# A change to a kernel

A Trainium2 kernel in raw Bass. Each change is traced through the code before it is run; then its result is given, and at the end why.

## The inputs

From the reference program:

~~~python
kernel_name = 'mk_gnn_resnorm_d4_gnn_r8_47b7a5'
~~~

The reference program's inputs, by name, type and shape:

~~~text
x: float32 [12500, 64]
src: int32 [412500]
dst: int32 [412500]
edge_attr_32: float32 [412500, 32]
edge_type_64: int32 [412500]
edge_weight1: float32 [412500, 1]
L0_gnn_basis: float32 [64, 64, 64]
L0_gnn_comp: float32 [64, 64]
L0_gnn_bias: float32 [64]
L0_gnn_res_w: float32 [64, 64]
L0_gnn_res_b: float32 [64]
L0_gnn_gamma: float32 [64]
L0_gnn_beta: float32 [64]
L1_gnn_W1: float32 [64, 128]
L1_gnn_b1: float32 [128]
L1_gnn_W2: float32 [128, 64]
L1_gnn_b2: float32 [64]
L2_gnn_mW1: float32 [160, 128]
L2_gnn_mb1: float32 [128]
L2_gnn_mW2: float32 [128, 64]
L2_gnn_mb2: float32 [64]
L2_gnn_uW1: float32 [128, 128]
L2_gnn_ub1: float32 [128]
L2_gnn_uW2: float32 [128, 64]
L2_gnn_ub2: float32 [64]
~~~

## The kernel

This version passes the check below. Parts that the changes do not touch are left out, as marked.

~~~python
import numpy as np
import concourse.bass as bass
from concourse import mybir
from contextlib import ExitStack
F32 = mybir.dt.float32
I32 = mybir.dt.int32
BF16 = mybir.dt.bfloat16
ALU = mybir.AluOpType
ACT = mybir.ActivationFunctionType
AX = mybir.AxisListType
N = 12500
E = 412500
P = 128
NT = 98
NP = NT * P
LAST = N - (NT - 1) * P
K = 26
EB = K * P
NB = 124
NR = 64
NQ = 7
ACCW = NP + P
NPAD = NB * EB - E
FAR = 1 << 20
GRP = [(g * 4, min(4, NT - g * 4)) for g in range((NT + 3) // 4)]
EPS = 1e-5
def build(nc, x, xT, meta, dstp, wgt, efT, base, ident, iota, basis, compT, l0v, res_wT,
          W1, l1b1, W2, l1b2, mW1, mb1, mW2, mb2, uW1, ub1, uW2, ub2, out):
    ctx = ExitStack()
    with ctx:
# ... lines 31 to 43 left out
        basei = sb("basei", [P, NB + 1], I32)
        basef = sb("basef", [P, NB + 1])
        X = sb("X", [P, NT * 64])
        Z = sb("Z", [P, NT * 65])
        deg = sb("deg", [P, NT])
        flagi = sb("flagi", [1, 1], I32)
        pcol = sb("pcol", [P, 1])
        dinv = sb("dinv", [P, NT])
        st1 = sb("st1", [P, NT])
        st2 = sb("st2", [P, NT])
        acc = sb("acc", [P, ACCW])
# ... lines 55 to 58 left out
        big = sb("big", [P, 4 * K * P])
        G = [big[:, j * K * P:(j + 1) * K * P] for j in range(2)]
        OH = [big[:, (j + 2) * K * P:(j + 3) * K * P] for j in range(2)]
        mt = [sb(f"mt{j}", [P, 3 * K], I32) for j in range(2)]
        wg = [sb(f"wg{j}", [P, K]) for j in range(2)]
        ix = [sb(f"ix{j}", [P, K], I32) for j in range(2)]
        rel = [sb(f"rel{j}", [P, K]) for j in range(2)]
# ... lines 66 to 69 left out
        B3 = [big[:, NT * 64 * q:NT * 64 * (q + 1)].rearrange("p (t f) -> p t f", f=64) for q in range(2)]
        def bc_f(v, t=NT, f=64):
            return v.unsqueeze(2).to_broadcast([P, t, f])
        def bc_t(v, t, f):
            return v.unsqueeze(1).to_broadcast([P, t, f])
# ... lines 75 to 79 left out
        def edge_phase(body):
            names = ["sa", "sb", "st", "sv", "su", "sn", "sz", "sl", "sq", "sr", "sx", "sw", "sk",
                     "m0", "m1", "acc", "ix", "pool", "rel", "oh", "mul", "pe",
# ... lines 83 to 95 left out
        def chain(eng, sem):
            n = [0]
            def link(ins):
                n[0] += 1
                ins.then_inc(sem, 1)
                eng.wait_ge(sem, n[0])
            return link
        def vec(i, n=64):
            return vb[:, i * 128:i * 128 + n]
        V_BIAS, V_RESB, V_GAM, V_BET, V_B1, V_B2, V_MB1, V_MB2, V_UB2 = range(9)
        def setup(sm, block, s):
            bas = big[0:64, 0:8192].rearrange("b (i o) -> b o i", o=64)
            cT = OH[1][0:64, 0:64]
            @block.sync
            def _(e):
                for h in range(2):
                    e.dma_start(big[0:64, 4096 * h:4096 * (h + 1)], basis).then_inc(sm["w"], 16)
                loads = [(pcol[:, :], iota[0:1, :].rearrange("a b -> b a")), (X[:, :], x), (idt[:, :], ident),
                         (io[:, :], iota), (basei[:, :], base.to_broadcast([P, NB + 1]))]
                for d, sr in loads:
                    e.dma_start(d, sr).then_inc(sm["l"], 16)
                e.wait_ge(sm["l"], 16 * len(loads))
                e.sem_inc(sm["go"], 1)
            @block.scalar
            def _(e):
                e.dma_start(cT, compT).then_inc(sm["w"], 16)
                loads = [(vec(i), l0v[i:i + 1, :].to_broadcast([P, 64])) for i in range(4)]
                loads += [(vec(V_B1, 128), l1b1.to_broadcast([P, 128])), (vec(V_B2), l1b2.to_broadcast([P, 64])),
                          (vec(V_MB1, 128), mb1.to_broadcast([P, 128])), (vec(V_MB2), mb2.to_broadcast([P, 64])),
                          (vec(V_UB2), ub2.to_broadcast([P, 64]))]
                for d, sr in loads:
                    e.dma_start(d, sr).then_inc(sm["v"], 16)
                e.wait_ge(sm["v"], 16 * len(loads))
            @block.tensor
            def _(e):
                e.wait_ge(sm["w"], 48)
                for o in range(64):
                    nc.tensor.matmul(PS[o // 8][:, (o % 8) * 64:(o % 8) * 64 + 64],
                                     bas[:, o, :], cT, start=True, stop=True)
            @block.vector
            def _(e):
                nc.vector.memset(ones[:, :], 1.0)
                e.wait_ge(sm["go"], 1)
                nc.vector.tensor_copy(basef[:, :], basei[:, :])
        phase(["w", "l", "go", "v"], setup)
        def ytab(sm, block, s):
            def loc(name, shape, dt=F32):
                return s.enter_context(nc.sbuf_tensor(name, shape, dt))
            xt = [loc(f"xt{q}", [P, 4 * P]) for q in range(2)]
            xr = loc("xr", [P, 4 * P])
            xh = loc("xh", [P, 4 * P], BF16)
            xA = [loc(f"xA{q}", [P, 4 * P], BF16) for q in range(2)]
            xB = [loc(f"xB{q}", [P, 4 * P], BF16) for q in range(2)]
            R = [loc(f"R{q}", [P, 4096], BF16) for q in range(3)]
            st = [OH[0], G[0], OH[1], G[1]]
            Wt = [big[:, c * 512:(c + 1) * 512].rearrange("p (r o) -> p r o", o=8) for c in range(8)]
            R3 = [R[q][:, :].rearrange("p (r o) -> p r o", o=64) for q in range(3)]
            da = acc[:, 0:NB * K]
            di = acc[:, NB * K:2 * NB * K].bitcast(I32)
            cnt = st1[:, 0:1]
            H = 2048
            LO, HI = slice(0, 64), slice(64, P)
            def wps(c):
                return PS[c][:, :].rearrange("p (o r) -> p r o", r=64)
            def store(e, t):
                for h in range(2):
                    u = 2 * t + h
                    e.wait_ge(sm["cv"], 2 * (u + 1))
                    e.wait_ge(sm["ca"], 2 * (u + 1))
                    e.dma_start(Yd[t * P:(t + 1) * P, h * H:(h + 1) * H], st[u % 4][:, 0:H]).then_inc(sm[f"y{u % 4}"], 16)
            @block.sync
            def _(e):
                def load(g):
                    t0, n = GRP[g]
                    if g >= 2:
                        e.wait_ge(sm["sp"], 7 * (g - 1))
                    for h in (LO, HI):
                        e.dma_start(xt[g % 2][h, 0:n * P], xT[:, t0 * P:(t0 + n) * P]).then_inc(sm[f"x{g % 2}"], 16)
                load(0)
                load(1)
                e.dma_start(di, dstp).then_inc(sm["d"], 16)
                for t in range(NT):
                    if t % 4 == 2 and t // 4 + 2 < len(GRP):
                        load(t // 4 + 2)
                    store(e, t)
                for u in range(4):
                    e.wait_ge(sm[f"y{u}"], 16 * len(range(u, 2 * NT, 4)))
# ... lines 183 to 188 stand in the diff
                    if g >= 2:
                        e.wait_ge(sm["m"], 8 * (GRP[g - 2][0] + 4))
                    v = xt[g % 2]
                    link(nc.gpsimd.tensor_copy(xA[g % 2][LO, a], v[LO, a]))
                    link(nc.gpsimd.tensor_copy(xB[g % 2][LO, a], v[LO, a]))
                    link(nc.gpsimd.tensor_copy(xh[HI, a], v[HI, a]))
                    link(nc.gpsimd.tensor_tensor(xr[HI, a], v[HI, a], xh[HI, a], ALU.subtract))
# ... lines 196 to 210 stand in the diff
                for t in range(NT):
                    e.wait_ge(sm["sp"], 7 * (t // 4 + 1))
                    q, a = (t // 4) % 2, slice((t % 4) * P, (t % 4 + 1) * P)
                    for c in range(8):
                        if t:
                            e.wait_ge(sm["cv" if c % 2 == 0 else "ca"], 4 * (t - 1) + c // 2 + 1)
                        o = slice(c * 512, (c + 1) * 512)
                        nc.tensor.matmul(PS[c][:, :], xA[q][:, a], R[0][:, o], start=True, stop=False)
                        nc.tensor.matmul(PS[c][:, :], xA[q][:, a], R[1][:, o], start=False, stop=False)
# ... lines 220 to 229 stand in the diff
                            e.wait_ge(sm[f"y{u % 4}"], 16 * (u // 4))
                        e.wait_ge(sm["m"], 8 * t + c + 1)
                        copy(st[u % 4][:, (c % 4) * 512:(c % 4) * 512 + 512], PS[c][:, :]).then_inc(sm[sem], 1)
            @block.vector
            def _(e):
                for c in range(9):
                    if c < 8:
                        e.wait_ge(sm["w0"], c + 1)
                        nc.vector.tensor_tensor(Wt[c], wps(c), R3[0][:, :, 8 * c:8 * c + 8],
                                                ALU.subtract).then_inc(sm["w1"], 1)
                    if c:
                        o = slice(8 * c - 8, 8 * c)
                        e.wait_ge(sm["w2"], c)
# ... lines 243 to 255 stand in the diff
                    if c < 8:
                        nc.scalar.activation(R3[0][:, :, 8 * c:8 * c + 8], wps(c), ACT.Copy).then_inc(sm["w0"], 1)
                    if 1 <= c < 9:
                        e.wait_ge(sm["w1"], c)
                        nc.scalar.activation(R3[1][:, :, 8 * c - 8:8 * c], Wt[c - 1], ACT.Copy).then_inc(sm["w2"], 1)
# ... lines 261 to 267 stand in the diff
            def body(sm, block, s):
                gv = [G[j][:, 0:K * F].rearrange("p (k f) -> p k f", f=F) for j in range(2)]
                oh = [OH[j][:, :].rearrange("p (k n) -> p k n", n=P) for j in range(2)]
                def sync(e):
                    def load(b, j):
                        e.dma_start(mt[j][:, :], meta[b]).then_inc(sm[f"m{j}"], 16)
                        if typed:
                            e.dma_start(wg[j][:, :], wgt[b]).then_inc(sm[f"m{j}"], 16)
                    load(0, 0)
                    with e.Fori(0, NB // 2, 1) as i:
                        for j in range(2):
                            e.wait_ge(sm["acc"], 2 * i + j + 2)
                            load(2 * i + j + 1, 1 - j)
                    for j in range(2):
                        e.wait_ge(sm[f"m{j}"], (32 if typed else 16) * (NB // 2 + 1 - j))
                def gpsimd(e):
                    with e.Fori(0, NB // 2, 1) as i:
                        for j in range(2):
                            e.wait_ge(sm["acc"], 2 * i + j + 1)
                            if typed:
                                e.wait_ge(sm["ix"], 2 * i + j + 1)
                            else:
                                e.wait_ge(sm[f"m{j}"], 16 * i + 16)
                            e.sem_inc(sm["pool"], 1)
                            idx = ix[j] if typed else mt[j]
                            for k in range(K):
                                e.indirect_dma_start(
                                    gv[j][:, k, 0:64], None, table,
                                    bass.IndirectOffsetOnAxis(ap=idx[:, k:k + 1], axis=0)).then_inc(sm[f"g{j}"], 16)
                def vector(e):
                    e.sem_inc(sm["acc"], 2)
                    def prep(b, j, n):
                        e.wait_ge(sm[f"m{j}"], (32 if typed else 16) * n)
                        if typed:
                            nc.vector.scalar_tensor_tensor(out=ix[j][:, :], in0=mt[j][:, 0:K], scalar=float(NR),
                                                           in1=mt[j][:, 2 * K:3 * K], op0=ALU.mult,
                                                           op1=ALU.add).then_inc(sm["ix"], 1)
                        nc.vector.tensor_scalar(rel[j][:, :], mt[j][:, K:2 * K], basef[:, bass.ds(b, 1)], None,
                                                ALU.subtract).then_inc(sm["rel"], 1)
                        e.wait_ge(sm["rel"], b + 1)
                        nc.vector.tensor_tensor(oh[j], bc_t(io[:, :], K, P), bc_f(rel[j][:, :], K, P),
                                                ALU.is_equal).then_inc(sm["oh"], 1)
                    if typed:
                        for j in range(2):
                            nc.vector.memset(gv[j][:, :, 64:65], 1.0)
                    prep(0, 0, 1)
                    with e.Fori(0, NB // 2, 1) as i:
                        for j in range(2):
                            b = 2 * i + j
                            prep(b + 1, 1 - j, i + 1 + j)
                            if typed:
                                e.wait_ge(sm[f"g{j}"], 16 * K * i + 16 * K)
                                nc.vector.tensor_tensor(gv[j][:, :, 0:64], gv[j][:, :, 0:64],
                                                        bc_f(wg[j][:, :], K, 64), ALU.mult).then_inc(sm["mul"], 1)
                            at = e.value_load(basei[0:1, bass.ds(b, 1)], min_val=0, max_val=N - 1)
                            e.wait_ge(sm["pe"], b + 1)
                            e.wait_ge(sm["acc"], b + 2)
                            dst = acc[0:F, bass.ds(at, P)]
                            nc.vector.tensor_tensor(dst, dst, PS[j][0:F, 0:P], ALU.add).then_inc(sm["acc"], 1)
                def tensor(e):
                    with e.Fori(0, NB // 2, 1) as i:
                        for j in range(2):
                            e.wait_ge(sm["oh"], 2 * i + j + 1)
                            if typed:
                                e.wait_ge(sm["mul"], 2 * i + j + 1)
                            else:
                                e.wait_ge(sm[f"g{j}"], 16 * K * i + 16 * K)
                            e.wait_ge(sm["acc"], 2 * i + j + 1)
                            for k in range(K):
                                last = nc.tensor.matmul(PS[j][0:F, 0:P], gv[j][:, k, :], oh[j][:, k, :],
                                                        start=(k == 0), stop=(k == K - 1))
                            last.then_inc(sm["pe"], 1)
                choose(sm, block, {"sync": sync, "gpsimd": gpsimd, "vector": vector, "tensor": tensor},
                       general(sm, table, typed, False))
            edge_phase(body)
        def choose(sm, block, fast, slow):
            engines = {"sync": block.sync, "gpsimd": block.gpsimd, "vector": block.vector,
                       "tensor": block.tensor, "scalar": block.scalar}
            for name in engines:
                def run(e, name=name):
                    v = e.value_load(flagi[0:1, 0:1], min_val=0, max_val=NB * EB)
# ... lines 349 to 355 left out
        def general(sm, table, typed, wide):
# ... lines 357 to 365 left out
            def chunks(e, f):
                with e.Fori(0, NB, 1) as b:
                    with e.Fori(0, K, 1) as k:
                        f(b, k, b * K + k)
            def tiles(e, f):
                with e.Fori(0, NT, 1) as t:
                    f(t)
            def sync(e):
# ... lines 374 to 378 left out
                else:
                    e.sem_inc(sm["sw"], 16)
                def f(b, k, c):
                    e.wait_ge(sm["sk"], c + 1)
                    e.dma_start(mI, meta[b].rearrange("p (s k) -> p s k", k=K)[:, :, bass.ds(k, 1)],
# ... lines 384 to 387 left out
                e.wait_ge(sm["sk"], NB * K + 1)
# ... lines 389 to 391 left out
                tiles(e, g)
                e.wait_ge(sm["sl"], NT * 16)
            def gpsimd(e):
                e.sem_inc(sm["sk"], 1)
                e.wait_ge(sm["sw"], 16 * 5)
                e.wait_ge(sm["sx"], 1)
                def f(b, k, c):
                    e.wait_ge(sm["sb"], c + 1)
                    e.sem_inc(sm["sq"], 1)
# ... lines 401 to 406 left out
                    e.sem_inc(sm["sq"], 1)
                    e.indirect_dma_start(Ad, bass.IndirectOffsetOnAxis(ap=iO, axis=0), new, None).then_inc(sm["sc"], 16)
                    e.wait_ge(sm["sc"], c * 16 + 16)
                    e.sem_inc(sm["sk"], 1)
                chunks(e, f)
            def tensor(e):
                def f(b, k, c):
# ... lines 414 to 420 left out
                    else:
                        e.wait_ge(sm["sg"], c * 16 + 16)
                        e.wait_ge(sm["sr"], c * L + L)
# ... lines 424 to 430 left out
                tiles(e, g)
            def vector(e):
                ready = chain(e, sm["sz"])
# ... lines 434 to 438 left out
                e.sem_inc(sm["sx"], 1)
                def f(b, k, c):
                    n = [0]
                    def link(ins):
                        n[0] += 1
                        ins.then_inc(sm["sr"], 1)
                        e.wait_ge(sm["sr"], c * L + n[0])
                    e.wait_ge(sm["sa"], c * 48 + 48)
                    if typed:
                        nc.vector.scalar_tensor_tensor(out=iS, in0=mI[:, 0:1], scalar=float(NR), in1=mI[:, 2:3],
                                                       op0=ALU.mult, op1=ALU.add)
# ... lines 450 to 453 left out
                    nc.vector.tensor_copy(dB, dF.to_broadcast([P, P])).then_inc(sm["sb"], 1)
                    e.wait_ge(sm["st"], c + 1)
                    link(nc.vector.tensor_scalar(S, PS[0][:, 0:P], dF, None, ALU.is_equal))
                    link(nc.vector.tensor_tensor(tmp, S, LT, ALU.mult))
                    link(nc.vector.tensor_reduce(cN, tmp, AX.X, ALU.add))
                    link(nc.vector.tensor_scalar(cN, cN, 0.0, None, ALU.is_gt))
                    link(nc.vector.scalar_tensor_tensor(out=oF, in0=pcol[:, :], scalar=float(NP), in1=dF,
                                                        op0=ALU.add, op1=ALU.subtract))
                    link(nc.vector.tensor_tensor(oF, oF, cN, ALU.mult))
# ... lines 463 to 469 left out
                    elif typed:
                        nc.vector.tensor_scalar(msg[:, 0:64], msg[:, 0:64], wS, None, ALU.mult).then_inc(sm["sv"], 1)
# ... lines 472 to 475 left out
                def g(t):
                    e.wait_ge(sm["st"], t + (NB * K + 1))
                    dst = acc[0:F, bass.ds(t * P, P)]
                    nc.vector.tensor_tensor(dst, dst, PS[3][0:F, 0:P], ALU.add).then_inc(sm["sx"], 1)
                tiles(e, g)
            return {"sync": sync, "gpsimd": gpsimd, "tensor": tensor, "vector": vector}
        PT = 14
        NPC = NT // PT
        PC = [slice(p * PT, (p + 1) * PT) for p in range(NPC)]
        ON_POOL = 2
        def ln_vector(e, link, sm, src, d, sq, pre=None):
            def step(p):
                if p < NPC:
# ... lines 489 to 492 left out
                    nc.vector.scalar_tensor_tensor(out=d[:, c, :], in0=bc_f(st1[:, c], PT), scalar=-1.0 / 64,
                                                   in1=src[:, c, :], op0=ALU.mult, op1=ALU.add).then_inc(sm["ld"], 1)
# ... lines 495 to 497 left out
                if p == NPC:
                    nc.vector.tensor_scalar(st2[:, :], st2[:, :], 1.0 / 64, EPS, ALU.mult, ALU.add).then_inc(sm["v"], 1)
# ... lines 500 to 506 left out
        def dense0(sm, block, s):
# ... lines 508 to 524 left out
            def _(e):
                nc.gpsimd.tensor_tensor(x3, x3, bc_t(vec(V_BET), NT, 64), ALU.add).then_inc(sm["xb"], 1)
                e.wait_ge(sm["dr"], 1)
                for p in range(NPC - ON_POOL, NPC):
                    nc.gpsimd.tensor_tensor(z3[:, PC[p], :], B3[1][:, PC[p], :], bc_f(dr[:, PC[p]], PT),
                                            ALU.mult).then_inc(sm["tp"], 1)
                for p in range(NPC):
                    last = nc.gpsimd.tensor_tensor(x3[:, PC[p], :], B3[1][:, PC[p], :], bc_f(st2[:, PC[p]], PT), ALU.mult)
                last.then_inc(sm["xb"], 1)
            @block.tensor
            def _(e):
                e.wait_ge(sm["w"], 32)
                e.wait_ge(sm["one"], 1)
                def stat(t0, n, src, bank, first, last):
                    full = n - 1 if t0 + n == NT else n
                    ins = nc.tensor.matmul(PS[bank][:, 0:full * 64], ones[:, :], src[:, t0:t0 + full, :],
                                           start=first, stop=last and full == n)
                    if full < n:
                        ins = nc.tensor.matmul(PS[bank][:, full * 64:n * 64], ones[0:LAST, :], src[0:LAST, NT - 1, :],
                                               start=first, stop=last)
                    return ins
                for g, (t0, n) in enumerate(GRP):
# ... lines 547 to 550 left out
                    for t in range(n):
                        nc.tensor.transpose(PS[PA[g % 3]][:, t * P:t * P + 65],
                                            acc[0:65, (t0 + t) * P:(t0 + t + 1) * P], idt[0:65, 0:65])
# ... lines 554 to 571 left out
            def _(e):
                link = chain(e, sm["d"])
                nc.vector.memset(xt[64:65, :, :], 1.0).then_inc(sm["one"], 1)
                for g, (t0, n) in enumerate(GRP):
# ... lines 576 to 579 left out
                    nc.vector.tensor_copy(deg[:, t0:t0 + n].unsqueeze(2), a[:, :, 64:65])
# ... lines 581 to 587 left out
                link(nc.vector.tensor_scalar(bn[0], bn[0], 1.0 / N, None, ALU.mult))
                for p in range(NPC):
                    nc.vector.tensor_tensor(z3[:, PC[p], :], z3[:, PC[p], :], bc_t(bn[0], PT, 64),
                                            ALU.subtract).then_inc(sm["bd"], 1)
# ... lines 592 to 595 left out
                nc.vector.tensor_scalar(bn[1], bn[1], 1.0 / N, EPS, ALU.mult, ALU.add).then_inc(sm["v"], 1)
                e.wait_ge(sm["r"], 1)
                link(nc.vector.reciprocal(bn[1], bn[1]))
                link(nc.vector.tensor_tensor(bn[1], bn[1], vec(V_GAM), ALU.mult))
                e.wait_ge(sm["xb"], 1)
                def pre(p):
                    c = PC[p]
                    link(nc.vector.tensor_tensor(z3[:, c, :], z3[:, c, :], bc_t(bn[1], PT, 64), ALU.mult))
# ... lines 604 to 609 left out
                nc.vector.tensor_tensor(dr, st2[:, :], dinv[:, :], ALU.mult).then_inc(sm["dr"], 1)
                e.wait_ge(sm["dr"], 1)
                nc.vector.tensor_copy(z65[:, :, 64:65], dg1.unsqueeze(2))
                for p in range(NPC - ON_POOL):
                    nc.vector.tensor_tensor(z3[:, PC[p], :], B3[1][:, PC[p], :], bc_f(dr[:, PC[p]], PT),
                                            ALU.mult).then_inc(sm["tv"], 1)
                nc.vector.memset(acc[0:64, NP:ACCW], 0.0)
# ... lines 617 to 653 left out
        def acc_copies(e, sm, F):
            for g, (t0, n) in enumerate(GRP):
                e.wait_ge(sm["at"], g + 1)
                nc.scalar.activation(acc[0:F, t0 * P:(t0 + n) * P], PS[6 + g % 2][0:F, 0:n * P],
                                     ACT.Copy).then_inc(sm["ac"], 1)
        def dense1(sm, block, s):
            hT = [OH[1][:, 512 * q:512 * q + 512] for q in range(2)]
            d2 = OH[0][:, 0:NT]
            NG = len(GRP)
            def back(e, g):
                t0, n = GRP[g]
                e.wait_ge(sm["t"], g + 1)
                nc.vector.tensor_copy(acc[0:64, t0 * P:(t0 + n) * P], PS[4 + g % 2][0:64, 0:n * P]).then_inc(sm["c"], 1)
# ... lines 667 to 680 left out
            def _(e):
                e.wait_ge(sm["w"], 48)
                def first(g):
# ... lines 684 to 686 left out
                    nc.tensor.matmul(PS[g % 2][:, 0:n * P], wA[0:65, 0:128], acc[0:65, t0 * P:(t0 + n) * P],
# ... lines 688 to 710 left out
            def _(e):
                link = chain(e, sm["a"])
                link(nc.vector.tensor_tensor(d2, dinv[:, :], dinv[:, :], ALU.mult))
                for g, (t0, n) in enumerate(GRP):
                    e.wait_ge(sm["q"], g + 1)
                    r = PS[2 + g % 2][:, 0:n * 64].rearrange("p (t f) -> p t f", f=64)
                    nc.vector.tensor_tensor(z3[:, t0:t0 + n, :], r, bc_f(d2[:, t0:t0 + n], n, 64),
                                            ALU.mult).then_inc(sm["z"], 1)
# ... lines 719 to 729 left out
            def _(e):
                nc.gpsimd.memset(acc[0:64, NP:ACCW], 0.0)
        def dense1b(sm, block, s):
            xT2 = [wB[:, :], wC[:, :]]
            pq = [G[0][:, 1024 * q:1024 * q + 1024].rearrange("p (t f) -> p t f", f=256) for q in range(3)]
            sq3 = big[:, 3200:3200 + NT * 64].rearrange("p (t f) -> p t f", f=64)
# ... lines 736 to 753 left out
            def _(e):
                for g, (t0, n) in enumerate(GRP):
                    if g >= 2:
                        e.wait_ge(sm["ev"], g - 1)
                    for t in range(n):
                        last = nc.tensor.transpose(PS[g % 2][:, t * P:t * P + 64], acc[0:64, (t0 + t) * P:(t0 + t + 1) * P],
# ... lines 760 to 786 left out
            def _(e):
                link = chain(e, sm["d"])
                for v in (OH[1][:, 3000:3000 + P], wA[64:128, :], wB[64:128, :], wC[64:128, :]):
                    nc.vector.memset(v, 0.0).then_inc(sm["zq"], 1)
                for g, (t0, n) in enumerate(GRP):
                    e.wait_ge(sm["pe"], g + 1)
                    a = PS[g % 2][:, 0:n * P].rearrange("p (t f) -> p t f", f=P)[:, :, 0:64]
                    nc.vector.tensor_tensor(z3[:, t0:t0 + n, :], a, bc_f(dinv[:, t0:t0 + n], n, 64),
                                            ALU.mult).then_inc(sm["ev"], 1)
# ... lines 796 to 804 left out
                e.sem_inc(sm["dr"], 1)
                for p in range(NPC - ON_POOL):
                    nc.vector.tensor_tensor(x3[:, PC[p], :], z3[:, PC[p], :], bc_f(st2[:, PC[p]], PT),
                                            ALU.mult).then_inc(sm["tv"], 1)
# ... lines 809 to 816 left out
            def _(e):
                nc.gpsimd.tensor_tensor(x3, x3, bc_t(vec(V_B2), NT, 64), ALU.add).then_inc(sm["xb"], 1)
                e.wait_ge(sm["dr"], 1)
                e.wait_ge(sm["ev"], NG)
                for p in range(NPC - ON_POOL, NPC):
                    nc.gpsimd.tensor_tensor(x3[:, PC[p], :], z3[:, PC[p], :], bc_f(st2[:, PC[p]], PT),
                                            ALU.mult).then_inc(sm["tp"], 1)
                nc.gpsimd.memset(acc[:, :], 0.0)
            @block.scalar
            def _(e):
# ... lines 827 to 829 left out
                def xcopy(g):
# ... lines 831 to 834 left out
                    nc.scalar.activation(xT2[g % 2][0:64, 0:n * P], PS[g % 2][0:64, 0:n * P], ACT.Copy).then_inc(sm["xc"], 1)
                xcopy(0)
                for g, (t0, n) in enumerate(GRP):
# ... lines 838 to 843 left out
                    nc.scalar.activation(pq[g % 3][:, 0:n, 0:128], b, ACT.Copy).then_inc(sm["ep"], 1)
        def wide(sm, block, s):
# ... lines 846 to 851 left out
            CH = [list(range(4 * q, min(4 * q + 4, K))) for q in range(NQ)]
            EFL = [(32 * (q % 4), 4 * q, 4 * (q // 4), len(CH[q])) for q in range(NQ)]
            FW = 16 * (NQ + 1)
            def sync(e):
# ... lines 856 to 865 left out
                with e.Fori(0, NB // 2, 1) as i:
                    for j in range(2):
                        e.wait_ge(sm["acc"], 2 * i + j + 2)
                        load(2 * i + j + 1, 1 - j)
                for j in range(2):
                    e.wait_ge(sm[f"m{j}"], 16 * (NB // 2 + 1 - j))
                    e.wait_ge(sm[f"f{j}"], FW * (NB // 2 + 1 - j))
            def gpsimd(e):
                with e.Fori(0, NB // 2, 1) as i:
                    for j in range(2):
                        e.wait_ge(sm["acc"], 2 * i + j + 1)
                        e.wait_ge(sm[f"m{j}"], 16 * i + 16)
                        e.sem_inc(sm["pool"], 1)
                        for k in range(K):
# ... lines 880 to 882 left out
            def vector(e):
                e.sem_inc(sm["acc"], 2)
                def prep(b, j, n):
                    e.wait_ge(sm[f"m{j}"], 16 * n)
                    nc.vector.tensor_scalar(rel[j][:, :], mt[j][:, K:2 * K], basef[:, bass.ds(b, 1)], None,
                                            ALU.subtract).then_inc(sm["rel"], 1)
                    e.wait_ge(sm["rel"], b + 1)
                    nc.vector.tensor_tensor(oh[j], bc_t(io[:, :], K, P), bc_f(rel[j][:, :], K, P),
                                            ALU.is_equal).then_inc(sm["oh"], 1)
                prep(0, 0, 1)
                with e.Fori(0, NB // 2, 1) as i:
                    for j in range(2):
                        b = 2 * i + j
                        prep(b + 1, 1 - j, i + 1 + j)
                        e.wait_ge(sm[f"g{j}"], 16 * K * i + 16 * K)
# ... lines 898 to 906 left out
                        e.wait_ge(sm["acc"], b + 2)
                        dst = acc[:, bass.ds(at, P)]
                        nc.vector.tensor_tensor(dst, dst, PS[4 + j][:, 0:P], ALU.add).then_inc(sm["acc"], 1)
            def scalar(e):
                with e.Fori(0, NB // 2, 1) as i:
                    for j in range(2):
                        b = 2 * i + j
                        def tr(q):
# ... lines 915 to 918 left out
                            nc.scalar.activation(oT[:, q % 2, 0:n], PS[q % 2][:, 0:n], ACT.Copy).then_inc(sm["oT"], 1)
# ... lines 920 to 926 left out
            def tensor(e):
                e.wait_ge(sm["w"], 64)
                with e.Fori(0, NB // 2, 1) as i:
                    for j in range(2):
# ... lines 931 to 935 left out
                        def agg(q):
                            e.wait_ge(sm["hd"], NQ * b + q + 1)
                            for c, k in enumerate(CH[q]):
                                last = nc.tensor.matmul(PS[4 + j][:, 0:P], hid[:, q % 3, c * P:(c + 1) * P], oh[j][:, k, :],
                                                        start=(k == 0), stop=(k == K - 1))
# ... lines 941 to 943 left out
                        e.wait_ge(sm["acc"], b + 1)
# ... lines 945 to 964 left out
        def dense2(sm, block, s):
# ... lines 966 to 972 left out
            xu, sq3 = B3[0], acc[:, 0:NT * 64].rearrange("p (t f) -> p t f", f=64)
# ... lines 974 to 977 left out
            def _(e):
                for d, sr in ((mW, mW2), (wA[:, 0:128], uW1), (u2, uW2), (ubc, ub1)):
                    e.dma_start(d, sr).then_inc(sm["w"], 16)
# ... lines 981 to 985 left out
            def _(e):
                e.wait_ge(sm["w"], 64)
                def first(g):
# ... lines 989 to 991 left out
                    for t in range(n):
                        last = nc.tensor.matmul(PS[g % 2][:, t * 64:t * 64 + 64], acc[:, (t0 + t) * P:(t0 + t + 1) * P],
# ... lines 994 to 1024 left out
            def _(e):
                for g, (t0, n) in enumerate(GRP):
# ... lines 1027 to 1029 left out
                    nc.gpsimd.tensor_tensor(c[:, 0:n, 64:128], bc_f(deg[:, t0:t0 + n], n, 64),
                                            bc_t(vec(V_MB2), n, 64), ALU.mult)
# ... lines 1032 to 1035 left out
                for p in range(NPC - ON_POOL, NPC):
                    nc.gpsimd.tensor_tensor(x3[:, PC[p], :], z3[:, PC[p], :], bc_f(st2[:, PC[p]], PT),
                                            ALU.mult).then_inc(sm["tp"], 1)
            @block.vector
            def _(e):
                link = chain(e, sm["d"])
# ... lines 1042 to 1066 left out
                link(nc.vector.tensor_scalar(st1[:, :], st2[:, :], EPS, None, ALU.subtract))
                e.sem_inc(sm["sv"], 1)
                e.wait_ge(sm["r"], 1)
                link(nc.vector.reciprocal(st2[:, :], st2[:, :]))
                link(nc.vector.tensor_tensor(dr, st2[:, :], dg1, ALU.mult))
                link(nc.vector.tensor_tensor(st1[:, :], st1[:, :], dr, ALU.mult))
                link(nc.vector.tensor_tensor(st1[:, :], st1[:, :], dr, ALU.mult))
# ... lines 1074 to 1076 left out
                link(nc.vector.tensor_tensor(st2[:, :], st2[:, :], dr, ALU.mult))
                e.sem_inc(sm["dr"], 1)
                for p in range(NPC - ON_POOL):
                    nc.vector.tensor_tensor(x3[:, PC[p], :], z3[:, PC[p], :], bc_f(st2[:, PC[p]], PT),
                                            ALU.mult).then_inc(sm["tv"], 1)
            @block.scalar
            def _(e):
                e.wait_ge(sm["w"], 64)
                def two(g):
# ... lines 1086 to 1089 left out
                    nc.scalar.activation(cT[g % 2][:, 0:n * P], PS[2 + g % 2][:, 0:n * P], ACT.Copy).then_inc(sm["c2"], 1)
# ... lines 1091 to 1119 left out
def _blocks(a, fill):
    full = np.full(((NB + 1) * EB,), fill, a.dtype)
    full[:E] = a.reshape(-1)
    return full.reshape(NB + 1, K, P).transpose(0, 2, 1)
def kernel(**inputs):
# ... lines 1125 to 1130 left out
    ef = np.zeros(((NB + 1) * EB, 32), np.float32)
    ef[:E] = g["edge_attr_32"]
    base = np.zeros((1, NB + 1), np.int32)
    base[0, :NB] = g["dst"][::EB]
    arrays = {
        "x": xp.reshape(NT, P, 64).transpose(1, 0, 2).reshape(P, NT * 64),
        "xT": xp.T,
        "meta": np.concatenate([src, dst, typ], axis=2),
        "dstp": dst[:NB].transpose(1, 0, 2).reshape(P, NB * K),
        "wgt": _blocks(g["edge_weight1"], 0),
"efT": ef.reshape(NB + 1, K, P, 32).transpose(0, 1, 3, 2),
# ... lines 1142 to 1167 left out
    args["out"] = nc.dram_tensor("out_0", (P, NT, 64), F32, kind="ExternalOutput").ap()
# ... lines 1169 to 1172 left out
~~~

## The check

Each version is built for the chip and then run in the instruction-level simulator with its race detector on. The run must end, and the outputs must be finite and agree with the reference within bounds. A version can fail by a data race, a semaphore race, a deadlock, NaN or inf, wrong values, a read of memory that it has not written, or a refusal by the build. The simulator fills memory that was never written with NaN and refuses most reads of bytes that still belong to an earlier tile.

## Change 1, to the kernel above

~~~diff
--- before.py
+++ after.py
@@ -183,6 +183,13 @@
             @block.gpsimd
             def _(e):
                 link = chain(e, sm["sp"])
+                flags = chain(e, sm["fl"])
+                a3 = da.rearrange("p (b k) -> p b k", k=K)
+                outside = (lambda: nc.gpsimd.tensor_copy(da, di),
+                           lambda: nc.gpsimd.tensor_tensor(a3, a3, bc_f(basef[:, 0:NB], NB, K), ALU.subtract),
+                           lambda: nc.gpsimd.tensor_scalar(da, da, 63.5, None, ALU.subtract),
+                           lambda: nc.gpsimd.tensor_tensor(da, da, da, ALU.mult),
+                           lambda: nc.gpsimd.tensor_scalar(da, da, 4100.0, None, ALU.is_gt))
                 for g, (t0, n) in enumerate(GRP):
                     a = slice(0, n * P)
                     e.wait_ge(sm[f"x{g % 2}"], 32 * (g // 2 + 1))
@@ -196,15 +203,12 @@
                     link(nc.gpsimd.tensor_copy(xA[g % 2][HI, a], xr[HI, a]))
                     link(nc.gpsimd.tensor_tensor(xr[HI, a], xr[HI, a], xA[g % 2][HI, a], ALU.subtract))
                     link(nc.gpsimd.tensor_copy(xB[g % 2][HI, a], xr[HI, a]))
-                e.wait_ge(sm["d"], 16)
-                d3 = di.rearrange("p (b k) -> p b k", k=K)
-                a3 = da.rearrange("p (b k) -> p b k", k=K)
-                link(nc.gpsimd.tensor_copy(a3, d3))
-                link(nc.gpsimd.tensor_tensor(a3, a3, basef[:, 0:NB].unsqueeze(2).to_broadcast([P, NB, K]), ALU.subtract))
-                link(nc.gpsimd.tensor_scalar(da, da, 63.5, None, ALU.subtract))
-                link(nc.gpsimd.tensor_tensor(da, da, da, ALU.mult))
-                link(nc.gpsimd.tensor_scalar(da, da, 4100.0, None, ALU.is_gt))
-                e.sem_inc(sm["fl"], 1)
+                    if g == 4:
+                        e.wait_ge(sm["d"], 16)
+                    if 4 <= g < 9:
+                        flags(outside[g - 4]())
+                e.wait_ge(sm["fc"], 1)
+                nc.gpsimd.memset(acc[:, :], 0.0)
             @block.tensor
             def _(e):
                 e.wait_ge(sm["ws"], 9)
@@ -220,10 +224,11 @@
                         nc.tensor.matmul(PS[c][:, :], xB[q][:, a], R[2][:, o], start=False,
                                          stop=True).then_inc(sm["m"], 1)
                 e.wait_ge(sm["fc"], 1)
+                e.wait_ge(sm["cv"], 4 * NT)
                 nc.tensor.matmul(PS[0][:, 0:1], ones[:, :], cnt, start=True, stop=True).then_inc(sm["fm"], 1)
-            def evac(e, par, sem, copy):
+            def evac(e, par, sem, copy, tiles):
                 e.wait_ge(sm["ws"], 9)
-                for t in range(NT):
+                for t in tiles:
                     for c in range(par, 8, 2):
                         u = 2 * t + c // 4
                         if u >= 4 and c % 4 == par:
@@ -243,13 +248,12 @@
                         nc.vector.tensor_tensor(Wt[c - 1][LO], Wt[c - 1][LO], R3[1][LO, :, o],
                                                 ALU.subtract).then_inc(sm["w3"], 1)
                 nc.vector.tensor_copy(R[2][HI, :], R[0][HI, :]).then_inc(sm["ws"], 1)
-                evac(e, 0, "cv", nc.vector.tensor_copy)
-                e.wait_ge(sm["fl"], 1)
+                evac(e, 0, "cv", nc.vector.tensor_copy, range(NT - 8))
+                e.wait_ge(sm["fl"], 5)
                 nc.vector.tensor_reduce(cnt, da, AX.X, ALU.add).then_inc(sm["fc"], 1)
+                evac(e, 0, "cv", nc.vector.tensor_copy, range(NT - 8, NT))
                 e.wait_ge(sm["fm"], 1)
                 nc.vector.tensor_scalar(flagi[:, :], PS[0][0:1, 0:1], float(NPAD), None, ALU.subtract)
-                e.wait_ge(sm["fc"], 1)
-                nc.vector.memset(acc[:, :], 0.0)
             @block.scalar
             def _(e):
                 for c in range(10):
@@ -261,7 +265,7 @@
                     if c >= 2:
                         e.wait_ge(sm["w3"], c - 1)
                         nc.scalar.activation(R3[2][LO, :, 8 * c - 16:8 * c - 8], Wt[c - 2][LO], ACT.Copy).then_inc(sm["ws"], 1)
-                evac(e, 1, "ca", lambda d, sr: nc.scalar.activation(d, sr, ACT.Copy))
+                evac(e, 1, "ca", lambda d, sr: nc.scalar.activation(d, sr, ACT.Copy), range(NT))
         phase(["w0", "w1", "w2", "w3", "ws", "x0", "x1", "sp", "d", "fl", "fc", "fm", "m", "cv", "ca", "y0", "y1", "y2", "y3"], ytab)
         def narrow(table, typed):
             F = 65 if typed else 64
~~~

### Trace

**Step 1. Hunks in order.**
- Hunk 1, gpsimd head: adds a second chain `flags` on `sm["fl"]`, view `a3`, and a tuple of five deferred operations over `da`, `di` (parts of `acc`) and `basef`.
- Hunk 2, gpsimd tail: removes the five linked operations on `sp` and the `sem_inc` of `fl`. It adds a wait on `d` at g = 4, one flag operation in each of groups 4 to 8, a final wait on `fc`, and a memset of all of `acc`.
- Hunk 3, tensor and `evac`: adds `e.wait_ge(sm["cv"], 4 * NT)` before the `cnt` matmul into `PS[0]`. `evac` gains a parameter `tiles`.
- Hunk 4, vector: evacuates tiles 0..89, waits for `fl` >= 5, reduces into `cnt` (`st1[:, 0:1]`), evacuates 90..97, waits for `fm`, writes `flagi`. Its `fc` wait and `acc` memset go.
- Hunk 5, scalar: passes `range(NT)`.

**Step 2. Names and operands of the five operations.**
`da` is `acc` columns 0..3223 (124 * 26 = 3224) and `di` is columns 3224..6447 as int32, so they are disjoint, and both lie inside the 12672 columns of `acc`. `bc_f(basef[:, 0:NB], NB, K)` expands to `v.unsqueeze(2).to_broadcast([P, NB, K])`, which is the removed expression exactly. `tensor_copy(da, di)` has shape [128, 3224] on both sides and walks the elements in the same order as the old 3-D views. Every operand is in SBUF, so GpSimd meets no PSUM. `basef` is written in the phase `setup`, an earlier call of `phase`. The lambdas are only called after `a3` exists.

**Step 3. Does gpsimd read `di` after its load lands?**
Sync issues `e.dma_start(di, dstp).then_inc(sm["d"], 16)` after `load(0)` and `load(1)`, before any store. Gpsimd waits for `d` >= 16 at g = 4, just ahead of `outside[0]`. One DMA uses `d`, so 16 is its full count. Sync reaches this issue without waiting for anything, since g = 0 and 1 skip the `sp` wait.

**Step 4. Counts on `sp` and `fl`.**
Each group issues seven `link` calls. After g = 0, `sp` is 7; after g = 4, it is 35; after g = 24, it is 175. A flag operation falls after the seventh and increments `fl` instead, so the count in `link` is not shifted. Tensor at t = 20 waits for 7 * 6 = 42, which is group 5; at t = 97 it waits for 7 * 25 = 175. Sync's `load(g)` waits for 7 * (g - 1), met by group g - 2. Had the flag operations stayed on `sp`, these waits would have opened early; the separate chain prevents it.

`flags` waits for `fl` >= 1, 2, 3, 4, 5 after its five operations, at g = 4, 5, 6, 7, 8. Each operation is complete before the next, including the in-place ones. Only gpsimd increments `fl`, and the vector threshold of 5 is the whole total.

**Step 5. Can the earlier vector wait form a cycle?**
Vector stops at `fl` >= 5 after evacuating tile 89. The fifth flag operation sits in group 8, which needs `m` >= 8 * (GRP[6][0] + 4) = 8 * 28 = 224, i.e. tiles 0..27 multiplied. Those need `cv` and `ca` of earlier tiles, all given within `range(90)`. The load for group 8 is issued by sync at t = 26, before `store(26)`, after stores of tiles 0..25, again below tile 90. So `fl` reaches 5 without anything that follows the wait.

After the reduction vector resumes at t = 90. Group 24 needs `m` >= 8 * (88 + 4) = 736, tiles 0..91. Tensor's tile 91 needs `cv` of tile 90, which vector produces after the reduction. Gpsimd waits for `fc` only after group 24, and `fc` comes from a reduction that depends on group 8. Tensor waits for `fc`, then `cv` 392, both produced by vector before its `fm` wait. No cycle appears.

**Step 6. The split of `evac`.**
For par 0, c takes 0, 2, 4, 6, four increments of `cv` per tile. Tiles 0..89 give 360; tiles 90..97 bring 392. At t = 90, c = 0: u = 180, buffer `st[0]`, wait `y0` >= 16 * 45 = 720, and `m` >= 721. These formulas use t directly, so no index restarts at the split. At t = 97, c = 6: u = 195, the wait of `y3` at 768 was taken at c = 4, and `m` >= 783. Scalar walks all 98 tiles with its former formulas.

**Step 7. Is `PS[0]` free when the `cnt` matmul writes it?**
`fc` now fires before the last eight tiles are evacuated, so it no longer covers the read of `PS[0]` at t = 97. The last read of bank 0 raises `cv` to 389. The added wait asks for 4 * 98 = 392, vector's total, and the increments are attached to the copies, so bank 0 is read out. In `evac` scalar takes only odd banks. The earlier matmuls into `PS[0]` are on the same engine, whose matmuls complete in program order per the Trainium skill's page on TensorE. Vector then reads `PS[0]` behind `fm` >= 1, so writer and reader of the bank are ordered.

**Step 8. `cnt` itself.**
`cnt` is written by the reduction with `fc` attached, and tensor waits for `fc` >= 1 before using it. Nothing in vector's tiles 90..97 touches `st1`: these copies write `st[...]`, parts of `big`. The reduction reads the final 0/1 flags, as `fl` = 5 marks completion of the `is_gt` operation. The value is that of the earlier version.

**Step 9. The moved memset.**
Could gpsimd zero `da` under the reduction? `e.wait_ge(sm["fc"], 1)` stands ahead of `nc.gpsimd.memset(acc[:, :], 0.0)`, and `fc` has one increment, on the completion of that reduction. Reads of `di` ended at the first flag operation, confirmed by its chain wait. The DMA write of `di` was completed at `d` = 16. The staging buffers of `evac` and `xt`, `xA`, `xB`, `xr`, `xh` are not in `acc`, so the DMA stores to `Yd` do not meet it. GpSimd's own earlier writes to `acc` were all waited for.

After the memset no semaphore is raised. The next use of `acc` comes after this `phase`; the body of `phase` is left out. The printed `dense1b` also ends gpsimd's visible stream with `memset(acc[:, :], 0.0)` before the accumulation phase, so a gpsimd tail without an increment is an accepted form, though the unseen barrier is what orders it.

**Step 10. Removed waits.**
Vector's `fc` wait guarded its own memset, which has left; the replacement engine carries the same wait. The old wait for `fl` >= 1 has become 5, agreeing with five increments. `phase` still names `fl`, `fc`, `fm` and `cv`, so no new semaphore is needed. GpSimd and VectorE may block each other on the shared port; by the SBUF page of the Trainium skill that costs time only.

**Step 11. Weighing.**
No fault was found in counts, shapes, bank use or order. The riskiest new access is the `cnt` matmul into `PS[0]` while tiles are still being evacuated, closed by `e.wait_ge(sm["cv"], 4 * NT)`; next is the gpsimd memset of `acc`, closed by its `fc` wait within the phase. The remaining doubt is the unseen phase end. The version is expected to pass.

Verdict before the run: it passes the check (chance of passing: 95 in 100).

### Result

The version passed the check.

## Why change 1 passed

A near version deadlocked:

~~~text
DeadlockException: Deadlock detected!
simulate(): machine quiescent with 50 timeline(s) still parked — deadlock:
  core 0 I-1216: parked on SemWait { wait: SyncWait { sync_type: semaphore, id: 116, ant_name: Some("m"), wait_mode: sem_ge_imm, wait_value: Some(736), wait_reg: None }, receive_overhead_ns: 35 }
  core 0 I-4244: parked on SemWait { wait: SyncWait { sync_type: semaphore, id: 117, ant_name: Some("cv"), wait_mode: sem_ge_imm, wait_value: Some(361), wait_reg: None }, receive_overhead_ns: 29 }
[cut]
~~~

From that version to this one:

~~~diff
--- before.py
+++ after.py
@@ -184,4 +184,11 @@
             def _(e):
                 link = chain(e, sm["sp"])
+                flags = chain(e, sm["fl"])
+                a3 = da.rearrange("p (b k) -> p b k", k=K)
+                outside = (lambda: nc.gpsimd.tensor_copy(da, di),
+                           lambda: nc.gpsimd.tensor_tensor(a3, a3, bc_f(basef[:, 0:NB], NB, K), ALU.subtract),
+                           lambda: nc.gpsimd.tensor_scalar(da, da, 63.5, None, ALU.subtract),
+                           lambda: nc.gpsimd.tensor_tensor(da, da, da, ALU.mult),
+                           lambda: nc.gpsimd.tensor_scalar(da, da, 4100.0, None, ALU.is_gt))
                 for g, (t0, n) in enumerate(GRP):
                     a = slice(0, n * P)
@@ -197,13 +204,8 @@
                     link(nc.gpsimd.tensor_tensor(xr[HI, a], xr[HI, a], xA[g % 2][HI, a], ALU.subtract))
                     link(nc.gpsimd.tensor_copy(xB[g % 2][HI, a], xr[HI, a]))
-                e.wait_ge(sm["d"], 16)
-                d3 = di.rearrange("p (b k) -> p b k", k=K)
-                a3 = da.rearrange("p (b k) -> p b k", k=K)
-                link(nc.gpsimd.tensor_copy(a3, d3))
-                link(nc.gpsimd.tensor_tensor(a3, a3, basef[:, 0:NB].unsqueeze(2).to_broadcast([P, NB, K]), ALU.subtract))
-                link(nc.gpsimd.tensor_scalar(da, da, 63.5, None, ALU.subtract))
-                link(nc.gpsimd.tensor_tensor(da, da, da, ALU.mult))
-                link(nc.gpsimd.tensor_scalar(da, da, 4100.0, None, ALU.is_gt))
-                e.sem_inc(sm["fl"], 1)
+                    if g == 4:
+                        e.wait_ge(sm["d"], 16)
+                    if 4 <= g < 9:
+                        flags(outside[g - 4]())
                 e.wait_ge(sm["fc"], 1)
                 nc.gpsimd.memset(acc[:, :], 0.0)
@@ -248,5 +250,5 @@
                 nc.vector.tensor_copy(R[2][HI, :], R[0][HI, :]).then_inc(sm["ws"], 1)
                 evac(e, 0, "cv", nc.vector.tensor_copy, range(NT - 8))
-                e.wait_ge(sm["fl"], 1)
+                e.wait_ge(sm["fl"], 5)
                 nc.vector.tensor_reduce(cnt, da, AX.X, ALU.add).then_inc(sm["fc"], 1)
                 evac(e, 0, "cv", nc.vector.tensor_copy, range(NT - 8, NT))
~~~

The weak place is vector's `e.wait_ge(sm["fl"], 5)`, which now stands between tiles 0..89 and tiles 90..97. Vector has raised `cv` to 4 * 90 = 360 when it stops there. The line that keeps this sound is `if 4 <= g < 9:` with `flags(outside[g - 4]())`. The fifth flag operation follows group 8, whose wait is `m` >= 8 * 28 = 224, tiles 0..27, all far below tile 90.

In the near version the five operations and `e.sem_inc(sm["fl"], 1)` stood after the whole group loop, while vector already stopped before tile 90. Group 24 waits for `m` >= 8 * (88 + 4) = 736, the value on which I-1216 is parked. Tensor at t = 91, c = 0 waits for `cv` >= 4 * 90 + 1 = 361, the value for I-4244, so `m` stays at 8 * 91 = 728. Vector, whose entry is likely in the cut part, waits for an `fl` that comes only after group 24. The deciding rule comes from the code: an increment must not depend on work that its waiter does only afterwards. The message confirms two of the three parked waits.

On a chip. No chip run of this version is shown, and a pass in the simulator leaves that open.

The trace in hindsight. The forecast was right. Step 5 decided it: it set the need of group 8 (224) against tile 90, and also derived 736 for group 24 and tile 91's need of `cv` from tile 90, two edges of the near version's cycle. Steps 4 and 6 support it with 42, 175, 360, 392, 720, 721, 768 and 783, which all recount. Step 7's 389 is 4 * 97 + 1. Step 9 rests on the left-out body of `phase` for the order between the gpsimd memset of `acc` and later phases; the pass settles that doubt for the simulator only.

To carry over. When an engine's evacuation loop is split around a wait, compute the last tile on which the awaited increment depends, through every engine, and check that it lies before the split.
